# A change to a kernel

A Trainium2 kernel in raw Bass. Each change is traced through the code before it is run; then its result is given, and at the end why.

## The inputs

The reference program's inputs, by name, type and shape:

~~~text
L0_attn_x: float32 [16, 256, 128]
L0_attn_w_qkv: float32 [128, 384]
L0_attn_b_qkv: float32 [384]
L0_attn_w_out: float32 [128, 128]
L0_attn_b_out: float32 [128]
L0_attn_w1_rpe: float32 [1, 32]
L0_attn_b1_rpe: float32 [32]
L0_attn_w2_rpe: float32 [32, 16]
L0_attn_b2_rpe: float32 [16]
L0_ffn_router_weight: float32 [8, 128]
L0_ffn_router_bias: float32 [8]
L0_ffn_gate_up_proj: float32 [8, 128, 512]
L0_ffn_gate_up_bias: float32 [8, 512]
L0_ffn_down_proj: float32 [8, 256, 128]
L0_ffn_down_bias: float32 [8, 128]
L1_attn_qk_w: float32 [128, 256]
L1_attn_qk_b: float32 [256]
L1_attn_v_w: float32 [128, 128]
L1_attn_cproj_w: float32 [128, 128]
L1_attn_resid_gain: float32 [1, 16, 1, 1]
L1_attn_skip_gain: float32 [1, 16, 1, 1]
L1_attn_centre_gain: float32 [1, 16, 1, 1]
L1_ffn_W: float32 [128, 128]
L1_ffn_b: float32 [128]
L1_ffn_V_r: float32 [128, 32]
L1_ffn_C: float32 [128, 32]
~~~

## The kernel

This version passes the check below. Parts that the changes do not touch are left out, as marked.

~~~python
from contextlib import ExitStack
import concourse.bass as bass
from concourse import mybir
ALU = mybir.AluOpType
ACT = mybir.ActivationFunctionType
F32 = mybir.dt.float32
BF16 = mybir.dt.bfloat16
U32 = mybir.dt.uint32
I32 = mybir.dt.int32
AX = mybir.AxisListType
P = 128
B, T, D = 16, 256, 128
H, HD = 16, 8
Q4 = 4
NT = B * T // P
E, I = 8, 256
# ... lines 17 to 20 left out
FLIGHT = 8
SPARE = FLIGHT * P
# ... lines 23 to 28 left out
PARTS = 3
PAIRS = 6
PART_ROWS = ((slice(0, 3), slice(3, 5), slice(5, 6)), (slice(1, 6, 2), slice(0, 5, 4), slice(2, 3)))
PART_DMAS = 6
QROWS = PAIRS * HD
MROW = 96
# ... lines 35 to 47 left out
class Step:
    def __init__(self, k, J=0, period=3, count=B):
        self.k, self.J, self.period, self.count = k, J, period, count
    def n(self, d=0):
        return self.k + d + self.period * self.J
    def turn(self, d=0):
        return (self.k + d) // self.period + self.J
    def has(self, d=0):
        return 0 <= self.k + d < self.count
    def buf(self, d=0):
        return (self.k + d) % self.period
class Shared:
    pass
def build(nc, x_in, w_qkv, b_qkv, w_out, b_out, w1_rpe, b1_rpe, w2_rpe, b2_rpe, router_w, router_b,
          gu_w, gu_b, down_w, down_b, qk_w, qk_b, v_w, cproj_w, resid, skip, centre, f_w, f_b, f_v, f_c,
          consts, rel, out):
    with ExitStack() as ctx:
        def sb(name, shape, dt=F32):
            return ctx.enter_context(nc.sbuf_tensor(name, shape, dt))
        def sem(name):
            return ctx.enter_context(nc.semaphore(name))
        v = Shared()
        v.sem = sem
        v.x_in, v.w_qkv, v.b_qkv, v.w_out, v.b_out, v.w1_rpe = x_in, w_qkv, b_qkv, w_out, b_out, w1_rpe
        v.b1_rpe, v.w2_rpe, v.b2_rpe, v.router_w, v.router_b, v.gu_w = b1_rpe, w2_rpe, b2_rpe, router_w, router_b, gu_w
        v.gu_b, v.down_w, v.down_b, v.qk_w, v.qk_b, v.v_w = gu_b, down_w, down_b, qk_w, qk_b, v_w
        v.cproj_w, v.resid, v.skip, v.centre, v.f_w, v.f_b = cproj_w, resid, skip, centre, f_w, f_b
        v.f_v, v.f_c, v.consts, v.rel, v.out = f_v, f_c, consts, rel, out
        v.ps = ctx.enter_context(nc.psum_tensor("ps", [P, 8, 512], F32))
        v.x = sb("x", [P, NT, D])
        v.rows = sb("rows", [P, NT, D + 2])
        v.gate = v.rows[:, :, 0:D]
        v.xnT = sb("xnT", [P, NT * P])
        v.probs = sb("probs", [P, 8, 1024])
        v.qs = sb("qs", [P, 3, H, T], BF16)
# ... lines 83 to 90 stand in the diff
        v.maskB = sb("maskB", [P, P], BF16)
        v.wqk0 = sb("wqk0", [P, 2, P])
        v.wqk1 = sb("wqk1", [P, 2, P])
        v.wv0 = sb("wv0", [P, P])
        v.wv1 = sb("wv1", [P, 2, P])
        v.wvs = sb("wvs", [P, P])
# ... lines 97 to 100 left out
        v.cols = sb("cols", [P, 8])
# ... lines 102 to 110 left out
        v.xb = sb("xb", [P, T])
        v.qkf = sb("qkf", [P, 2, T])
        v.qkr = sb("qkr", [P, 2, T])
        v.qk3 = sb("qk3", [P, 2, PARTS, T], BF16)
# ... lines 115 to 118 left out
        v.rden = sb("rden", [P, T])
        v.on = sb("on", [P, T])
        v.share = v.cst[:, C_UT:C_UT + T]
        v.cum = sb("cum", [P, T])
        v.yt = sb("yt", [P, T])
        v.stat = sb("stat", [P, 4, NT])
        v.eps = sb("eps", [P, 1])
        v.wgu = v.qs[:, 1:3].rearrange("p b h t -> p (b h t)").bitcast(F32).rearrange("p (e n) -> p e n", e=E)
        v.wdn = v.ks[:, 1].rearrange("p h t -> p (h t)").bitcast(F32).rearrange("p (e c n) -> p e c n", e=E, c=2)
        v.biases = v.tabA[:].rearrange("p h u -> p (h u)")[:, 0:BIASES * P]
        v.w_load, v.b_zero, v.b_load = sem("ex_weights"), sem("ex_bias_zero"), sem("ex_biases")
        v.squares = v.probs[:, 6:8, :].rearrange("p a b -> p (a b)").rearrange("p (t d) -> p t d", d=D)
        v.scratch = v.probs[:, 0:6, :].rearrange("p a b -> p (a b)")
# ... lines 132 to 137 stand in the diff
        setup(nc, v)
        attention(nc, v, 0)
        attention(nc, v, 1, middle(nc, v, experts(nc, v)))
def setup(nc, v):
    sem = v.sem
    ps, cst, x, gate, xnT = v.ps, v.cst, v.x, v.gate, v.xnT
    at = [0]
    def take(n, rows=P):
# ... lines 146 to 151 left out
    wqkv, wqk = take(3 * P), take(2 * P)
    rows = take(6 * P, 1).rearrange("p (a b) -> p a b", b=P)
# ... lines 154 to 171 left out
    w_load = sem("su_weights")
# ... lines 173 to 182 left out
    zeroed = sem("su_zeroed")
# ... lines 184 to 190 left out
    with nc.Block() as block:
# ... lines 192 to 264 left out
        def _(sp):
# ... lines 266 to 296 left out
            for dst, src in loads:
                sp.dma_start(dst, src).then_inc(w_load, 16)
# ... lines 299 to 306 left out
            for i, src in enumerate((v.bias_r, v.bias_f)):
                sp.dma_start((v.tabA, v.tabB)[i][:], bass.AP(src, 1, [[1, P], [REL, H], [1, TAB]])).then_inc(tab_ld[i], 16)
# ... lines 309 to 311 left out
            sp.dma_start(v.slots_in[:, :].rearrange("(t p) d -> p t d", p=P),
                         zero.unsqueeze(1).broadcast_to([P, SLOT_TILES, D + 2])).then_inc(eb_load, 16)
# ... lines 314 to 317 left out
        def _(pool):
            for buf in range(3):
# ... lines 320 to 330 stand in the diff
            nc.vector.memset(v.eps[:], EPS).then_inc(ln, 1)
# ... lines 332 to 338 left out
            nc.vector.tensor_scalar(hid[0:RPE, :], relb, rpc[:, 0:1], rpc[:, 1:2], ALU.mult, ALU.add).then_inc(hidden, 1)
            dve.wait_ge(hidden, 1)
            nc.vector.tensor_scalar(hid[0:RPE, :], hid[0:RPE, :], 0.0, None, ALU.max).then_inc(hidden, 1)
            for i in range(4):
                nc.vector.tensor_copy(w2p[:, 4 * i:4 * i + 4], w2[:, i:H:4]).then_inc(hidden, 1)
            dve.wait_ge(c_load, 16 * 3)
            nc.vector.tensor_copy(v.eyeb[:], eye).then_inc(copied, 1)
            nc.vector.tensor_copy(v.maskA[:], cst[:, C_MA:C_MA + P]).then_inc(copied, 1)
            nc.vector.tensor_copy(v.maskB[:], cst[:, C_MB:C_MB + P]).then_inc(copied, 1)
            nc.vector.tensor_copy(flipb, flip).then_inc(copied, 1)
            dve.wait_ge(bias_mm, 2)
            nc.vector.tensor_copy(brv, ps[0:H, 1, :]).then_inc(bias_cp, 1)
            nc.vector.tensor_copy(bfw, ps[0:H, 0, :]).then_inc(bias_cp, 1)
            layernorm_vector(nc, dve, v, ln, sq, rs, x_load, 1)
            dve.wait_ge(w_load, 16 * W_LOADS)
# ... lines 354 to 478 left out
def pipeline(eng, body, first, loop, rounds, last, period, count):
    for k in range(first, loop):
        body(Step(k, 0, period, count))
    with eng.Fori(0, rounds) as J:
        for r in range(period):
            body(Step(loop + r, J, period, count))
    for k in range(loop + period * rounds, last + 1):
        body(Step(k, 0, period, count))
def experts(nc, v):
    sem = v.sem
    ps, cst, wgu, wdn, biases = v.ps, v.cst, v.wgu, v.wdn, v.biases
    eye = cst[:, C_EYE:C_EYE + P]
    at = [0]
# ... lines 492 to 495 left out
    rows = take(FLIGHT).bitcast(U32)
# ... lines 497 to 511 left out
    dn_full, y_evac = sem("ex_dn_full"), sem("ex_y_evac")
# ... lines 513 to 515 left out
        def body(s):
            if s.has(1):
                b = s.buf(1)
                if s.has(-7):
                    done = 2 * (s.n(-7) + 1)
                    sp.wait_ge(y_evac, done if isinstance(done, int) else sp.snap(sp.to_reg(done)))
                sp.dma_start(xg[:, b, :], v.slots_in[bass.ds(s.n(1) * P, P), :]).then_inc(x_load[b], 16)
# ... lines 523 to 532 left out
        def body(s):
            if s.has():
                e = expert(s, 0)
            if s.has(1):
                b = s.buf(1)
                pe.wait_ge(x_load[b], 16 * (s.turn(1) + 1))
                if s.has(-1):
                    pe.wait_ge(x_evac, s.n(-1) + 1)
                nc.tensor.transpose(ps[:, 2 + b % 2, 0:P], xg[:, b, 0:D], eye).then_inc(x_full, 1)
            if s.has():
                b = s.buf() % 2
                pe.wait_ge(x_evac, s.n() + 1)
                if s.has(-2):
                    pe.wait_ge(clipped, 2 * (s.n(-2) + 1))
                nc.tensor.matmul(ps[:, b, :], xgT[:, b, :], wgu[:, bass.ds(e, 1), :].rearrange("p a n -> p (a n)"),
                                 start=True, stop=False)
                nc.tensor.matmul(ps[:, b, :], onesb, gub[:, bass.ds(e, 1), :].rearrange("p a n -> p (a n)"),
                                 start=False, stop=True).then_inc(gu_full, 1)
            if s.has(-3):
                e3 = expert(s, -3)
            if s.has(-2):
                b = s.buf(-2) % 2
                pe.wait_ge(a_done, s.n(-2) + 1)
                if s.has(-4):
                    pe.wait_ge(a_evac, s.n(-4) + 1)
                for c in range(2):
                    mm = nc.tensor.transpose(ps[:, 4 + b, P * c:P * c + P], ac[:, b, P * c:P * c + P], eye)
                mm.then_inc(a_full, 1)
            if s.has(-3):
                b = s.buf(-3) % 2
                pe.wait_ge(a_evac, s.n(-3) + 1)
                if s.has(-5):
                    pe.wait_ge(y_evac, 2 * (s.n(-5) + 1))
                o = ps[:, 6 + b, 0:D]
                for c in range(2):
                    nc.tensor.matmul(o, acT[:, b, P * c:P * c + P],
                                     wdn[:, bass.ds(e3, 1), c, :].rearrange("p a n -> p (a n)"), start=(c == 0), stop=False)
                nc.tensor.matmul(o, onesb, dnb[:, bass.ds(e3, 1), :].rearrange("p a n -> p (a n)"),
                                 start=False, stop=True).then_inc(dn_full, 1)
        run(pe, body)
    def scalar(act):
        def body(s):
            if s.has(1):
                b = s.buf(1) % 2
                act.wait_ge(x_full, s.n(1) + 1)
                if s.has(-1):
                    act.wait_ge(gu_full, s.n(-1) + 1)
                nc.scalar.activation(xgT[:, b, :], ps[:, 2 + b, 0:P], ACT.Copy).then_inc(x_evac, 1)
            if s.has(-2):
                b = s.buf(-2) % 2
                act.wait_ge(a_full, s.n(-2) + 1)
                if s.has(-4):
                    act.wait_ge(dn_full, s.n(-4) + 1)
                nc.scalar.activation(acT[:, b, :], ps[:, 4 + b, 0:I], ACT.Copy).then_inc(a_evac, 1)
            if s.has():
                b = s.buf() % 2
                act.wait_ge(clipped, 2 * s.n() + 1)
                if s.has(-2):
                    act.wait_ge(glu, s.n(-2) + 1)
                nc.scalar.activation(sg[:, b, :], gt[:, b, :], ACT.Sigmoid, scale=ALPHA).then_inc(sig, 1)
        run(act, body)
    def vector(dve):
        def body(s):
            if s.has():
                b = s.buf() % 2
                dve.wait_ge(gu_full, s.n() + 1)
                if s.has(-2):
                    dve.wait_ge(glu, s.n(-2) + 1)
                    dve.wait_ge(a_done, s.n(-2) + 1)
                nc.vector.tensor_scalar(gt[:, b, :], ps[:, b, 0:I], LIMIT, None, ALU.min).then_inc(clipped, 1)
                nc.vector.tensor_scalar(up[:, b, :], ps[:, b, I:2 * I], LIMIT, -LIMIT, ALU.min, ALU.max
                                        ).then_inc(clipped, 1)
            if s.has(-1):
                b = s.buf(-1) % 2
                dve.wait_ge(glu, s.n(-1) + 1)
                dve.wait_ge(clipped, 2 * (s.n(-1) + 1))
                if s.has(-3):
                    dve.wait_ge(a_full, s.n(-3) + 1)
                nc.vector.scalar_tensor_tensor(ac[:, b, :], up[:, b, :], 1.0, gl[:, b, :], ALU.add, ALU.mult
                                               ).then_inc(a_done, 1)
            if s.has(-3):
                dve.wait_ge(dn_full, s.n(-3) + 1)
                if s.has(-7):
                    dve.wait_ge(y_store[s.buf(-7) % 4], 16 * (2 * s.turn(-7) + s.buf(-7) // 4 + 1))
                b = s.buf(-3)
                nc.vector.tensor_tensor(rows[:, b:b + 1], xg[:, b, D:D + 1], cst[:, C_SPARE + b:C_SPARE + b + 1], ALU.max
                                        ).then_inc(y_evac, 1)
                nc.vector.tensor_scalar(yo[:, b % 4, :], ps[:, 6 + b % 2, 0:D], xg[:, b, D + 1:D + 2], None, ALU.mult
                                        ).then_inc(y_evac, 1)
        run(dve, body)
    def gpsimd(pool):
        def body(s):
            if s.has(-4):
                pool.wait_ge(y_evac, 2 * (s.n(-4) + 1))
            if s.has():
                b = s.buf() % 2
                pool.wait_ge(sig, s.n() + 1)
                if s.has(-2):
                    pool.wait_ge(a_done, s.n(-2) + 1)
                nc.gpsimd.tensor_tensor(gl[:, b, :], gt[:, b, :], sg[:, b, :], ALU.mult).then_inc(glu, 1)
            if s.has(-4):
                b = s.buf(-4)
                nc.gpsimd.indirect_dma_start(v.mixed[:, :], bass.IndirectOffsetOnAxis(ap=rows[:, b:b + 1], axis=0),
                                             yo[:, b % 4, :], None).then_inc(y_store[b % 4], 16)
        run(pool, body)
    return sync, gpsimd, vector, scalar, tensor
def middle(nc, v, before):
    sem = v.sem
    ps, gate, x, xnT, cst, stat = v.ps, v.gate, v.x, v.xnT, v.cst, v.stat
# ... lines 642 to 766 left out
    def tensor(pe, projections):
        before[4](pe)
        def turn(g):
            pe.wait_ge(nrm, 4 * (g + 1))
            if g >= 3:
                pe.wait_ge(trc, g - 2)
            for c in range(4):
                mm = nc.tensor.transpose(ps[:, g % 3, P * c:P * c + P], gate[:, 4 * g + c, :], eye)
            mm.then_inc(tr, 1)
        def product(g):
# ... lines 777 to 781 left out
            for c in range(4):
                t = 4 * g + c
                o = ps[:, 3 + g % 4, D * c:D * c + D]
                mm = nc.tensor.matmul(o, xnT[:, P * t:P * t + P], v.feff[:], start=False, stop=True,
                                      skip_group_check=True)
# ... lines 787 to 797 left out
class Units:
# ... lines 799 to 808 left out
    def before(self, k, pos):
        n = len(self.order) * k + pos - 3
        while n >= 0:
            kk, p = divmod(n, len(self.order))
            kind, j = self.order[p]
            if self.exists(kk, kind):
                return kind, j, kk - k
            n -= 3
        return None
def attention(nc, v, layer, ahead_of=None):
# ... lines 819 to 825 stand in the diff
    bq, bk = (0, 1) if layer == 0 else (3, 4)
    ring = ps[:, 0:6, :].rearrange("p (s b) n -> p s (b n)", s=3)
    od = ps[:, 6, :]
    misc = ps[:, 7, :]
    def sem(name):
        return v.sem(f"l{layer}_{name}")
    full = {"A": sem("a_full"), "B": sem("b_full")}
# ... lines 833 to 841 stand in the diff
    y_evac, mt_evac = sem("y_evac"), sem("mt_evac")
# ... lines 843 to 849 stand in the diff
    if layer == 0:
        sorted_in = sem("sorted_in")
        labelled = sem("labelled")
    else:
        e_full, e_evac, shaped = sem("e_full"), sem("e_evac"), sem("shaped")
# ... lines 855 to 867 stand in the diff
    COUNT = {"QK": 2, "V": 2, "E": 2, "Y": 1, "M": 1}
    def misc_free(eng, s, use):
        at = MISC.index(use)
        for back in range(0, -3, -1):
            for m in reversed(MISC[:at] if back == 0 else MISC):
                if s.has(back + LAG[m]):
                    eng.wait_ge(EVAC[m], COUNT[m] * (s.n(back + LAG[m]) + 1))
                    return
    def heads_of(kind, j):
        if layer == 0:
            return range(4 * (j // 2), 4 * (j // 2) + 4), j % 2, T
        if j < 4:
# ... lines 880 to 886 stand in the diff
            def ahead(*counts):
# ... lines 888 to 908 stand in the diff
                sp.wait_ge(mt_evac, turned)
                sp.dma_start(qs[MROW:MROW + PARTS, b].rearrange("c h (u p) -> c (h u) p", p=P), mT[:]
                             ).then_inc(max_ld[b], 16)
# ... lines 912 to 928 stand in the diff
                sp.wait_ge(v.b_load, 16)
            for b in range(3):
                uses = len(range(b, B, 3))
                sp.wait_ge(max_ld[b], 16 * uses)
# ... lines 933 to 951 stand in the diff
            nc.gpsimd.tensor_tensor(m3[:, 0], m, nothing, ALU.add).then_inc(max_parts, 1)
# ... lines 953 to 955 left out
            nc.gpsimd.tensor_tensor(m3[:, 1], mres[:], nothing, ALU.add).then_inc(max_parts, 1)
# ... lines 957 to 959 left out
        def _(pool):
            if layer == 0:
                for k in range(TOPK):
                    if k:
                        pool.wait_ge(sorted_in, 16 * NT)
                    nc.gpsimd.tensor_copy(v.rows[:, :, D:D + 1], v.rowid[:, k].unsqueeze(2)).then_inc(labelled, 1)
                    nc.gpsimd.tensor_copy(v.rows[:, :, D + 1:D + 2], v.wt[:, k].unsqueeze(2)).then_inc(labelled, 1)
                    pool.wait_ge(labelled, 2 * (k + 1))
                    for t in range(NT):
                        nc.gpsimd.indirect_dma_start(v.slots_in[:, :],
                                                     bass.IndirectOffsetOnAxis(ap=v.place[:, k, t:t + 1], axis=0),
# ... lines 971 to 980 stand in the diff
                    parts_gpsimd(pool, s)
            if layer:
                ahead_of[1](pool)
                pool.wait_ge(v.cleared, 4)
                body(first)
            emit(pool, body)
        @block.vector
        def _(dve):
            def maximum(s, j, slot):
                heads, t, w = heads_of("A", j)
                dve.wait_ge(full["A"], NU * s.n() + j + 1)
                nc.vector.tensor_reduce(mx[:, s.buf(), t, heads[0]:heads[-1] + 1],
                                        ring[:, slot].rearrange("p (h n) -> p h n", n=w), AX.X, ALU.max
                                        ).then_inc(used["A"], 1)
            def add_bias(s, j, slot):
                heads, c, _ = heads_of("B", j)
                off = P * (1 - c)
                dve.wait_ge(full["B"], NU * s.n(-1) + j + 1)
                if s.has(-2):
                    dve.wait_ge(pv_done, NU * s.n(-2) + j + 1)
# ... lines 1001 to 1024 stand in the diff
                nc.vector.tensor_tensor(cum[:], cum[:], v.share, ALU.mult).then_inc(shaped, 1)
                dve.wait_ge(shaped, n + 1)
                nc.vector.tensor_tensor(on[:], on[:], cum[:], ALU.add).then_inc(shaped, 1)
            def maximum_parts(s):
                m = mx[:, s.buf()].rearrange("p t h -> p h t")
                n = 4 * s.n()
                dve.wait_ge(used["A"], NU * (s.n() + 1))
# ... lines 1032 to 1038 left out
                dve.wait_ge(max_parts, n + 3)
                nc.vector.tensor_tensor(m3[:, 2], mres[:], m3[:, 1], ALU.subtract).then_inc(max_parts, 1)
# ... lines 1041 to 1080 stand in the diff
                    nc.vector.memset(v.biases.bitcast(F32), 0.0).then_inc(v.b_zero, 1)
            if layer:
                ahead_of[2](dve)
            emit(dve, body)
# ... lines 1085 to 1103 stand in the diff
                act.wait_ge(v_full, s.n() + 1)
# ... lines 1105 to 1111 stand in the diff
                                         ).then_inc(v_evac, 1)
            def max_rows(s):
                act.wait_ge(mt_full, s.n() + 1)
                if s.has(-1):
                    act.wait_ge(max_ld[s.buf(-1)], 16 * (s.turn(-1) + 1))
                nc.scalar.activation(mT[:], misc[0:PARTS * 2 * H, 0:P // 2].bitcast(BF16), ACT.Copy).then_inc(mt_evac, 1)
            def exponential(s, j, slot):
                if layer == 0:
                    act.wait_ge(used["B"], NU * s.n(-1) + j + 1)
                    nc.scalar.activation(probs[:, j, :], probs[:, j, :], ACT.Exp).then_inc(exp_done, 1)
# ... lines 1122 to 1153 stand in the diff
                ahead_of[3](act, lambda: parts_one(first), lambda: parts_two(first))
                act.wait_ge(v.transposed, G)
            emit(act, body)
        @block.tensor
        def _(pe):
            def batch_tokens(s, d):
                return xnT[:, bass.ds(s.n(d) * T, T)]
            def slot_free(s, pos):
                former = U.before(s.k, pos)
                if former:
                    kind, j, back = former
                    pe.wait_ge(used[kind], NU * s.n(back - (kind == "B")) + j + 1)
            def first_pass(s, pos, j):
                b, o = s.buf(), ring[:, U.slot(s.k, pos)]
                heads, t, w = heads_of("A", j)
                if j == 0:
                    pe.wait_ge(stack_ld[b], 16 * STACK_DMAS * (s.turn() + 1))
                slot_free(s, pos)
                for n, h in enumerate(heads):
                    last = n == len(heads) - 1
                    q = qs[0:MROW, b, h, P * t:P * t + P]
                    at = o[:, w * n:w * n + w]
                    if layer == 0:
# ... lines 1177 to 1180 left out
                        mm = nc.tensor.matmul(at, q, ks[0:MROW, b, h, :], start=False, stop=True, skip_group_check=True)
                    elif w == T:
# ... lines 1183 to 1186 left out
                        mm = nc.tensor.matmul(at, q, ks[0:MROW, b, h, :], start=False, stop=True, skip_group_check=True)
                    else:
# ... lines 1189 to 1191 left out
                        mm = nc.tensor.matmul(at, q, ks[0:MROW, b, h, 0:P], start=False, stop=True, skip_group_check=True)
                    if last:
                        mm.then_inc(full["A"], 1)
            def second_pass(s, pos, j):
                b, o = s.buf(-1), ring[:, U.slot(s.k, pos)]
                heads, c, w = heads_of("B", j)
                if j == 0:
                    pe.wait_ge(max_ld[b], 16 * (s.turn(-1) + 1))
                slot_free(s, pos)
                for n, h in enumerate(heads):
                    k = ks[0:MROW + PARTS, b, h, P * c:P * c + P]
                    at = o[:, w * n:w * n + w]
                    if layer == 0:
                        mm = nc.tensor.matmul(at, k, qs[0:MROW + PARTS, b, h, :], start=(n % 2 == 0), stop=True, skip_group_check=True)
                    elif w == T:
# ... lines 1207 to 1210 left out
                        mm = nc.tensor.matmul(at, k, qs[0:MROW + PARTS, b, h, :], start=False, stop=True, skip_group_check=True)
                    else:
                        if n % 4 == 0:
                            nc.tensor.matmul(o[:, P * n:P * n + 4 * P], eyeb[:], maskB[:].unsqueeze(1).broadcast_to([P, 4, P]),
                                             start=True, stop=False, skip_group_check=True)
                        mm = nc.tensor.matmul(at, k, qs[0:MROW + PARTS, b, h, P:T], start=False, stop=True, skip_group_check=True)
                    if n == len(heads) - 1:
                        mm.then_inc(full["B"], 1)
            def values(s, d, j):
                b = s.buf(d)
                heads, c, w = heads_of("B", j)
# ... lines 1222 to 1248 stand in the diff
                    if s.has(-2):
                        for j in range(LATE, NU):
# ... lines 1251 to 1262 stand in the diff
                        pe.wait_ge(xb_done, s.n() + 1)
                        w = v.wv0[:] if layer == 0 else v.wv1[:, 0, :]
                        for c in range(2):
# ... lines 1266 to 1282 stand in the diff
                        mm.then_inc(y_full, 1)
                    if U.exists(s.k, kind):
                        (first_pass if kind == "A" else second_pass)(s, pos, j)
# ... lines 1286 to 1294 stand in the diff
                    nc.tensor.transpose(misc[0:PARTS * 2 * H, 0:P // 2].bitcast(BF16),
                                        m3[:].rearrange("p c h t -> p (c h t)"), eyeb[:]).then_inc(mt_full, 1)
            if layer:
                ahead_of[4](pe, lambda: projections(first))
            emit(pe, body)
# ... lines 1300 to 1344 left out
~~~

## The check

Each version is built for the chip and then run in the instruction-level simulator with its race detector on. The run must end, and the outputs must be finite and agree with the reference within bounds. A version can fail by a data race, a semaphore race, a deadlock, NaN or inf, wrong values, a read of memory that it has not written, or a refusal by the build. The simulator fills memory that was never written with NaN and refuses most reads of bytes that still belong to an earlier tile.

## Change 1, to the kernel above

~~~diff
--- before.py
+++ after.py
@@ -83,8 +83,11 @@
         v.ks = sb("ks", [P, 3, H, T], BF16)
         v.tabB = sb("tabB", [P, H, TAB])
         v.tabA = sb("tabA", [P, H, TAB], BF16)
-        v.vpad = sb("vpad", [P, 3, 8, 160])
-        v.onespad = sb("onespad", [P, 4, 32])
+        v.vpad = sb("vpad", [P, 3, 8, 128])
+        v.nothing = sb("nothing", [P, 2 * H])
+        v.ev = sb("ev", [P, 2, T])
+        v.raw = sb("raw", [P, T])
+        v.rec = sb("rec", [P, 2 * H])
         v.cst = sb("cst", [P, C_ALL])
         v.eyeb = sb("eyeb", [P, P], BF16)
         v.maskA = sb("maskA", [P, P], BF16)
@@ -132,6 +135,8 @@
         v.bias_f = nc.dram_tensor("bias_f", (H, REL), F32, kind="Internal")
         v.bias_r = nc.dram_tensor("bias_r", (H, REL), BF16, kind="Internal")
         v.parts_d = nc.dram_tensor("parts_d", (3, 2, PAIRS, P, T), BF16, kind="Internal")
+        v.od_d = nc.dram_tensor("od_d", (8, 2, 16, T), F32, kind="Internal")
+        v.rec_d = nc.dram_tensor("rec_d", (H, T), F32, kind="Internal")
         v.bias3_d = nc.dram_tensor("bias3_d", (PARTS, BIASES, P), BF16, kind="Internal")
         v.slots_in = nc.dram_tensor("slots_in", (SLOT_TILES * P, D + 2), F32, kind="Internal")
         v.mixed = nc.dram_tensor("mixed", (SPARE + TOPK * B * T, D), F32, kind="Internal")
@@ -320,11 +325,11 @@
                 nc.gpsimd.memset(v.qs[:, buf].bitcast(F32), 0.0).then_inc(zeroed, 1)
                 nc.gpsimd.memset(v.ks[:, buf].bitcast(F32), 0.0).then_inc(zeroed, 1)
             nc.gpsimd.memset(v.vpad[:], 0.0).then_inc(zeroed, 1)
-            nc.gpsimd.memset(v.onespad[:], 0.0).then_inc(zeroed, 1)
+            nc.gpsimd.memset(v.nothing[:], 0.0).then_inc(zeroed, 1)
             pool.wait_ge(zeroed, 8)
-            for i in range(4):
-                nc.gpsimd.memset(v.onespad[:, i, 8 * i:8 * i + 8], 1.0).then_inc(zeroed, 1)
-            pool.wait_ge(zeroed, 12)
+            nc.gpsimd.memset(v.vpad[:].rearrange("p b c (i w) -> p (b c i) w", w=32)[:, :, HD:2 * HD], 1.0
+                             ).then_inc(zeroed, 1)
+            pool.wait_ge(zeroed, 9)
             nc.gpsimd.memset(v.ks[MROW:P].rearrange("p b h t -> p (b h t)").bitcast(F32), PAIR_OF_MINUS_ONES).then_inc(zeroed, 1)
         @block.vector
         def _(dve):
@@ -819,7 +824,7 @@
     U = Units(8 if layer == 0 else 6)
     NU = U.count
     ps, x, gate, xnT, probs, qs, ks = v.ps, v.x, v.gate, v.xnT, v.probs, v.qs, v.ks
-    cst, vpad, onespad, cols, xb, cum = v.cst, v.vpad, v.onespad, v.cols, v.xb, v.cum
+    vpad, cols, xb, cum, ev, raw, rec = v.vpad, v.cols, v.xb, v.cum, v.ev, v.raw, v.rec
     qkf, qkr, qk3, mx, mres, m3, mT = v.qkf, v.qkr, v.qk3, v.mx, v.mres, v.m3, v.mT
     rden, on, yt, eyeb, maskA, maskB = v.rden, v.on, v.yt, v.eyeb, v.maskA, v.maskB
     wqk, wo = (v.wqk0, v.wo0) if layer == 0 else (v.wqk1, v.wo1)
@@ -833,9 +838,6 @@
     used = {"A": sem("a_used"), "B": sem("b_used")}
     exp_done = sem("exp_done") if layer == 0 else used["B"]
     pv_done = sem("pv_done")
-    if layer:
-        added = sem("added")
-        sum_done = sem("sum_done")
     qk_full, v_full = sem("qk_full"), sem("v_full")
     y_full, mt_full = sem("y_full"), sem("mt_full")
     qk_evac, v_evac = sem("qk_evac"), sem("v_evac")
@@ -843,7 +845,9 @@
     s1_done, r1_done, s2_done, s3_done = sem("s1"), sem("r1"), sem("s2"), sem("s3")
     xb_done = sem("xb")
     max_parts = sem("max_parts")
-    rd_done, on_done = sem("rd"), sem("on")
+    ev_done, rd_done, on_done = sem("ev"), sem("rd"), sem("on")
+    od_st, raw_ld, sum_ld = sem("od_stored"), sem("raw_loaded"), sem("sums_loaded")
+    rec_st, rec_ld = sem("rec_stored"), sem("rec_loaded")
     part_st = [sem(f"part_st{i}") for i in range(3)]
     stack_ld = [sem(f"stack_ld{i}") for i in range(3)]
     max_ld = [sem(f"max_ld{i}") for i in range(3)]
@@ -855,13 +859,14 @@
         fin_done = sem("fin")
         out_st = [sem(f"out_st{i}") for i in range(3)]
     STACK_DMAS = 2
-    first = Step(-1, 0, 3, B)
+    first = Step(-2, 0, 3, B)
     LATE = 2 if layer else 6
-    PROJECT = 10 if layer else 11
-    GROUPS = 4
+    SCALE = 2 if layer else 0
+    INVERT = 7
+    PROJECT = 10 if layer else 8
     LOOP = 3
     MISC = ["QK", "V", "E", "Y", "M"] if layer else ["QK", "V", "Y", "M"]
-    LAG = {"QK": 1, "V": 0, "E": -2, "Y": -2, "M": 0}
+    LAG = {"QK": 2, "V": 0, "E": -3, "Y": -3, "M": 0}
     EVAC = {"QK": qk_evac, "V": v_evac, "Y": y_evac, "M": mt_evac}
     if layer:
         EVAC["E"] = e_evac
@@ -880,7 +885,7 @@
             return range(4 * j, 4 * j + 4), (1 if kind == "A" else 0), T
         return range(8 * (j - 4), 8 * (j - 4) + 8), (0 if kind == "A" else 1), P
     def emit(eng, body):
-        pipeline(eng, body, 0 if layer else -1, LOOP, 4, B + 1, 3, B)
+        pipeline(eng, body, -1 if layer else -2, LOOP, 3, B + 2, 3, B)
     with nc.Block() as block:
         @block.sync
         def _(sp):
@@ -888,21 +893,49 @@
                 return [c if isinstance(c, int) else sp.snap(sp.to_reg(c)) for c in counts]
             def stacks(s):
                 b = s.buf(1)
-                first, second, third, stored, scored = ahead(
-                    s.n(1) + 1, s.n(1) + 1, s.n(1) + 1, 16 * PART_DMAS * (s.turn(1) + 1), NU * (s.n(-2) + 1))
-                for c, made, wait in ((0, s1_done, first), (1, s2_done, second), (2, s3_done, third)):
-                    sp.wait_ge(made, wait)
-                    for a in range(2):
-                        rows = PART_ROWS[a][c]
-                        sp.dma_start(v.parts_d[b, a, rows].rearrange("r p t -> p r t"),
-                                     qk3[:, a, c, :].unsqueeze(1).broadcast_to([P, PARTS - c, T])
-                                     ).then_inc(part_st[b], 16)
+                stored, scored = ahead(16 * PART_DMAS * (s.turn(1) + 1), NU * (s.n(-2) + 1))
                 sp.wait_ge(part_st[b], stored)
                 if s.has(-2):
                     sp.wait_ge(full["B"], scored)
                 for a, stack in ((0, qs), (1, ks)):
                     sp.dma_start(stack[0:QROWS, b].rearrange("r h t -> r (h t)"),
                                  v.parts_d[b, a].rearrange("r (d h) t -> (r d) (h t)", d=HD)).then_inc(stack_ld[b], 16)
+            def parts(s, c):
+                b = s.buf(2)
+                (done,) = ahead(s.n(2) + 1)
+                sp.wait_ge((s1_done, s2_done, s3_done)[c], done)
+                for a in range(2):
+                    sp.dma_start(v.parts_d[b, a, PART_ROWS[a][c]].rearrange("r p t -> p r t"),
+                                 qk3[:, a, c, :].unsqueeze(1).broadcast_to([P, PARTS - c, T])
+                                 ).then_inc(part_st[b], 16)
+            def outputs_out(s):
+                done, loaded = ahead(s.n(-2) + 1, 16 * (s.n(-3) + 1))
+                if s.has(-3):
+                    sp.wait_ge(raw_ld, loaded)
+                sp.wait_ge(ev_done, done)
+                for r in range(2):
+                    sp.dma_start(v.od_d[:, r].rearrange("k d t -> k (d t)"), ev[:, r, :]).then_inc(od_st, 16)
+            def sums_in(s):
+                stored, written = ahead(32 * (s.n(-2) + 1), 16 * (s.n(-3) + 1))
+                sp.wait_ge(od_st, stored)
+                if s.has(-3):
+                    sp.wait_ge(rec_st, written)
+                sp.dma_start(rec[:], bass.AP(v.od_d, HD * T, [[16 * T, H], [2 * H, HD], [1, 2 * H]])).then_inc(sum_ld, 16)
+            def outputs_in(s):
+                (used_up,) = ahead(s.n(-3) + 1)
+                if s.has(-3):
+                    sp.wait_ge(on_done, used_up)
+                sp.dma_start(raw[:], v.od_d[:].rearrange("k r d t -> (k r) d t")[:, 0:HD]).then_inc(raw_ld, 16)
+            def inverses_out(s):
+                done, loaded = ahead(s.n(-2) + 1, 16 * (s.n(-3) + 1))
+                if s.has(-3):
+                    sp.wait_ge(rec_ld, loaded)
+                sp.wait_ge(rd_done, done)
+                sp.dma_start(v.rec_d[:, :].rearrange("h (e t) -> (h e) t", e=HD), rec[:]).then_inc(rec_st, 16)
+            def inverses_in(s):
+                (written,) = ahead(16 * (s.n(-2) + 1))
+                sp.wait_ge(rec_st, written)
+                sp.dma_start(rden[:], v.rec_d[:, :].unsqueeze(1).broadcast_to([H, HD, T])).then_inc(rec_ld, 16)
             def maxima(s):
                 b = s.buf()
                 (turned,) = ahead(s.n() + 1)
@@ -912,17 +945,29 @@
             def body(s):
                 if s.has(1):
                     stacks(s)
+                if s.has(2):
+                    parts(s, 0)
+                if s.has(-2):
+                    outputs_out(s)
+                if s.has(2):
+                    parts(s, 1)
+                if s.has(-2):
+                    sums_in(s)
+                    outputs_in(s)
+                if s.has(2):
+                    parts(s, 2)
+                if s.has(-2):
+                    inverses_out(s)
+                    inverses_in(s)
                 if s.has():
                     maxima(s)
             if layer:
                 ahead_of[0](sp)
-                body(first)
+                for c in range(PARTS):
+                    parts(first, c)
                 sp.wait_ge(v.cleared, 4)
             emit(sp, body)
             if layer == 0:
-                sp.wait_ge(full["B"], NU * (B - 1))
-                sp.dma_start(v.wgu, v.gu_w.rearrange("e h n -> h e n")).then_inc(v.w_load, 16)
-                sp.dma_start(v.wdn, v.down_w.rearrange("e (c i) h -> i e c h", c=2)).then_inc(v.w_load, 16)
                 sp.wait_ge(v.b_zero, 1)
                 sp.dma_start(v.biases[0:PARTS, :], v.bias3_d[:].rearrange("c r n -> c (r n)")).then_inc(v.b_load, 16)
                 sp.wait_ge(v.w_load, 32)
@@ -933,19 +978,14 @@
                 if layer:
                     sp.wait_ge(out_st[b], 16 * uses)
         def rest_one(eng, ops, s):
-            eng.wait_ge(s1_done, s.n(1) + 1)
+            eng.wait_ge(s1_done, s.n(2) + 1)
             ops.tensor_tensor(qkr[:], qkf[:], qk3[:, :, 0, :], ALU.subtract).then_inc(r1_done, 1)
         def rest_two(eng, ops, s):
-            eng.wait_ge(s2_done, s.n(1) + 1)
+            eng.wait_ge(s2_done, s.n(2) + 1)
             ops.tensor_tensor(qk3[:, :, 2, :], qkr[:], qk3[:, :, 1, :], ALU.subtract).then_inc(s3_done, 1)
-        def add_tiles(pool, s, g):
-            pool.wait_ge(pv_done, NU * s.n(-2) + 4 + g // 2 + 1)
-            later = probs[:, g, :].rearrange("p (h t) -> p h t", t=T)[:, :, P:T]
-            second = probs[:, 4 + g // 2, :].rearrange("p (h t) -> p h t", t=P)[:, 4 * (g % 2):4 * (g % 2) + 4, :]
-            nc.gpsimd.tensor_tensor(later, later, second, ALU.add).then_inc(added, 1)
         def parts_gpsimd(pool, s):
             m = mx[:, s.buf()].rearrange("p t h -> p h t")
-            nothing = onespad[:].rearrange("p a b -> p (a b)")[:, 8:8 + 2 * H].rearrange("p (h t) -> p h t", t=2)
+            nothing = v.nothing[:].rearrange("p (h t) -> p h t", t=2)
             n = 4 * s.n()
             pool.wait_ge(used["A"], NU * (s.n() + 1))
             pool.wait_ge(mt_full, s.n(-1) + 1)
@@ -971,10 +1011,7 @@
                                                      v.rows[:, t, :], None).then_inc(sorted_in, 16)
                 pool.wait_ge(sorted_in, 16 * TOPK * NT)
             def body(s):
-                if layer and s.has(-2):
-                    for g in range(GROUPS):
-                        add_tiles(pool, s, g)
-                if s.has(1) and (layer or s.k >= LOOP):
+                if s.has(2) and (layer or s.k >= LOOP):
                     rest_one(pool, nc.gpsimd, s)
                     rest_two(pool, nc.gpsimd, s)
                 if layer == 0 and s.has() and s.k >= LOOP:
@@ -1001,24 +1038,23 @@
                 nc.vector.tensor_tensor(probs[:, j, :].rearrange("p (h n) -> p h n", n=T),
                                         ring[:, slot].rearrange("p (h n) -> p h n", n=T),
                                         v.tabB[:, heads[0]:heads[0] + 4, off:off + T], ALU.add).then_inc(used["B"], 1)
-            def divide(s):
+            def invert(s):
+                dve.wait_ge(sum_ld, 16 * (s.n(-2) + 1))
+                nc.vector.reciprocal(rec[:], rec[:]).then_inc(rd_done, 1)
+            def scale(s):
+                dve.wait_ge(raw_ld, 16 * (s.n(-3) + 1))
+                dve.wait_ge(rec_ld, 16 * (s.n(-3) + 1))
+                if s.has(-4):
+                    dve.wait_ge(y_full, s.n(-4) + 1)
                 if layer == 0:
-                    dve.wait_ge(pv_done, NU * (s.n(-2) + 1))
+                    nc.vector.tensor_tensor(on[:], raw[:], rden[:], ALU.mult).then_inc(on_done, 1)
                 else:
-                    dve.wait_ge(sum_done, GROUPS * (s.n(-2) + 1))
-                nc.vector.reciprocal(rden[:], od[:, T:2 * T]).then_inc(rd_done, 1)
-                dve.wait_ge(rd_done, s.n(-2) + 1)
-                if s.has(-3):
-                    dve.wait_ge(y_full, s.n(-3) + 1)
-                if layer == 0:
-                    nc.vector.tensor_tensor(on[:], od[:, 0:T], rden[:], ALU.mult).then_inc(on_done, 1)
-                else:
-                    nc.vector.scalar_tensor_tensor(on[:], od[:, 0:T], cols[:, 5:6], rden[:], ALU.mult, ALU.mult
+                    nc.vector.scalar_tensor_tensor(on[:], raw[:], cols[:, 5:6], rden[:], ALU.mult, ALU.mult
                                                    ).then_inc(on_done, 1)
             def add_shape(s):
-                dve.wait_ge(e_full, s.n(-2) + 1)
-                dve.wait_ge(on_done, s.n(-2) + 1)
-                n = 2 * s.n(-2)
+                dve.wait_ge(e_full, s.n(-3) + 1)
+                dve.wait_ge(on_done, s.n(-3) + 1)
+                n = 2 * s.n(-3)
                 nc.vector.tensor_tensor_scan(cum[:], v.onesT[:], misc[:, T:2 * T], 0.0, ALU.mult, ALU.add).then_inc(e_evac, 1)
                 nc.vector.tensor_tensor(on[:], misc[:, 0:T], on[:], ALU.add).then_inc(e_evac, 1)
                 dve.wait_ge(e_evac, n + 2)
@@ -1041,40 +1077,37 @@
             def project(s):
                 y = yt[:].rearrange("p (c d) -> p c d", c=2)
                 o = misc[:, 0:T].rearrange("p (c d) -> p c d", c=2)
-                dve.wait_ge(y_full, s.n(-2) + 1)
-                g = gate[:, bass.ds(s.n(-2) * 2, 2), :]
+                dve.wait_ge(y_full, s.n(-3) + 1)
+                g = gate[:, bass.ds(s.n(-3) * 2, 2), :]
                 if layer == 0:
-                    if s.k == 2:
+                    if s.k == 3:
                         dve.wait_ge(sorted_in, 16 * TOPK * NT)
                     nc.vector.tensor_tensor(g, o, v.bo[:].unsqueeze(1).broadcast_to([P, 2, D]), ALU.add).then_inc(y_evac, 1)
                 else:
-                    xt = x[:, bass.ds(s.n(-2) * 2, 2), :]
-                    if s.has(-3):
-                        dve.wait_ge(out_st[s.buf(-3)], 16 * (s.turn(-3) + 1))
+                    xt = x[:, bass.ds(s.n(-3) * 2, 2), :]
+                    if s.has(-4):
+                        dve.wait_ge(out_st[s.buf(-4)], 16 * (s.turn(-4) + 1))
                     nc.vector.tensor_tensor(y, o, g, ALU.mult).then_inc(y_evac, 1)
-                    dve.wait_ge(y_evac, s.n(-2) + 1)
+                    dve.wait_ge(y_evac, s.n(-3) + 1)
                     nc.vector.tensor_tensor(y, xt, y, ALU.add).then_inc(fin_done, 1)
             def body(s):
-                if layer == 0 and s.k == 0:
-                    rest_one(dve, nc.vector, s)
-                    rest_two(dve, nc.vector, s)
                 for pos, (kind, j) in enumerate(U.order):
-                    if layer == 0 and pos == 1 and s.has(-2):
-                        divide(s)
+                    if pos == SCALE and s.has(-3):
+                        scale(s)
                     if U.exists(s.k, kind):
                         (maximum if kind == "A" else add_bias if layer == 0 else lambda *a: None)(s, j, U.slot(s.k, pos))
                     if kind == "A" and j == NU - 1 and s.has() and (layer or s.k < LOOP):
                         maximum_parts(s)
-                    if layer and pos == 4 and s.has(-2):
-                        divide(s)
-                    if layer and pos == 7 and s.has(-2):
+                    if layer and pos == 6 and s.has(-3):
                         add_shape(s)
-                    if layer == 0 and s.has(1):
-                        if pos == 1 and s.k < LOOP and s.k != 0:
+                    if pos == INVERT and s.has(-2):
+                        invert(s)
+                    if layer == 0 and s.has(2):
+                        if pos == 1 and s.k < LOOP:
                             rest_one(dve, nc.vector, s)
-                        if pos == 4 and s.k < LOOP and s.k != 0:
+                        if pos == 4 and s.k < LOOP:
                             rest_two(dve, nc.vector, s)
-                    if pos == PROJECT and s.has(-2):
+                    if pos == PROJECT and s.has(-3):
                         project(s)
                 if layer == 0 and s.k == B:
                     dve.wait_ge(full["A"], NU * B)
@@ -1085,19 +1118,19 @@
         @block.scalar
         def _(act):
             def parts_one(s):
-                act.wait_ge(qk_full, s.n(1) + 1)
-                if s.has():
-                    act.wait_ge(s3_done, s.n() + 1)
+                act.wait_ge(qk_full, s.n(2) + 1)
+                if s.has(1):
+                    act.wait_ge(s3_done, s.n(1) + 1)
                 nc.scalar.activation(qkf[:, 0], misc[:, 0:T], ACT.Identity, bias=cols[:, bq:bq + 1], scale=QSCALE
                                      ).then_inc(qk_evac, 1)
                 nc.scalar.activation(qkf[:, 1], misc[:, T:2 * T], ACT.Identity, bias=cols[:, bk:bk + 1]
                                      ).then_inc(qk_evac, 1)
-                act.wait_ge(qk_evac, 2 * (s.n(1) + 1))
-                if s.has():
-                    act.wait_ge(part_st[s.buf()], 16 * PART_DMAS * (s.turn() + 1))
+                act.wait_ge(qk_evac, 2 * (s.n(2) + 1))
+                if s.has(1):
+                    act.wait_ge(part_st[s.buf(1)], 16 * PART_DMAS * (s.turn(1) + 1))
                 nc.scalar.activation(qk3[:, :, 0, :], qkf[:], ACT.Copy).then_inc(s1_done, 1)
             def parts_two(s):
-                act.wait_ge(r1_done, s.n(1) + 1)
+                act.wait_ge(r1_done, s.n(2) + 1)
                 nc.scalar.activation(qk3[:, :, 1, :], qkr[:], ACT.Copy).then_inc(s2_done, 1)
             def values(s):
                 b = s.buf()
@@ -1105,7 +1138,7 @@
                 if s.has(-3):
                     act.wait_ge(pv_done, NU * (s.n(-3) + 1))
                 pv = misc[:, 0:2 * P].rearrange("p (c n) -> p c n", c=2)
-                dst = vpad[:, b].rearrange("p c (i w) -> p c i w", w=40)
+                dst = vpad[:, b].rearrange("p c (i w) -> p c i w", w=32)
                 for c in range(2):
                     nc.scalar.activation(dst[:, 4 * c:4 * c + 4, :, 0:HD],
                                                pv[:, c, :].rearrange("p (q i d) -> p q i d", q=4, i=4), ACT.Copy
@@ -1122,32 +1155,40 @@
                 else:
                     act.wait_ge(full["B"], NU * s.n(-1) + j + 1)
                     if s.has(-2):
-                        act.wait_ge(sum_done, GROUPS * s.n(-2) + (j + 1 if j < 4 else 2 * (j - 4) + 2))
+                        act.wait_ge(pv_done, NU * s.n(-2) + j + 1)
                     nc.scalar.activation(probs[:, j, :], ring[:, slot], ACT.Exp).then_inc(exp_done, 1)
+            def outputs(s):
+                act.wait_ge(pv_done, NU * (s.n(-2) + 1))
+                if s.has(-3):
+                    act.wait_ge(od_st, 32 * (s.n(-3) + 1))
+                nc.scalar.activation(ev[:].rearrange("p r t -> p (r t)"), od, ACT.Copy).then_inc(ev_done, 1)
             def store(s):
-                b = s.buf(-2)
-                act.wait_ge(fin_done, s.n(-2) + 1)
-                act.dma_start(v.out[bass.ds(s.n(-2), 1)].rearrange("b (c p) d -> p (b c) d", p=P),
+                b = s.buf(-3)
+                act.wait_ge(fin_done, s.n(-3) + 1)
+                act.dma_start(v.out[bass.ds(s.n(-3), 1)].rearrange("b (c p) d -> p (b c) d", p=P),
                              yt[:].rearrange("p (c d) -> p c d", c=2)).then_inc(out_st[b], 16)
             def body(s):
                 if s.has():
                     if s.has(-1):
                         act.wait_ge(v_full, s.n(-1) + 1)
                     nc.scalar.activation(xb[:], xnT[:, bass.ds(s.n() * T, T)], ACT.Copy).then_inc(xb_done, 1)
-                if s.k == 0:
-                    parts_one(s)
-                    parts_two(s)
                 for pos, (kind, j) in enumerate(U.order):
+                    if pos == (0 if layer else 1) and s.has(-2):
+                        outputs(s)
                     if kind == "B" and U.exists(s.k, kind):
                         exponential(s, j, U.slot(s.k, pos))
-                    if pos == 1 and s.has(1) and s.k != 0:
+                    if pos == 1 and s.has(2):
                         parts_one(s)
-                    if pos == 4 and s.has(1) and s.k != 0:
+                    if pos == 4 and s.has(2):
                         parts_two(s)
                     if pos == 4 and s.has():
                         values(s)
-                if layer and s.has(-2):
+                if layer and s.has(-3):
                     store(s)
+                if layer == 0 and s.k == B:
+                    act.wait_ge(full["B"], NU * (B - 1))
+                    act.dma_start(v.wgu, v.gu_w.rearrange("e h n -> h e n")).then_inc(v.w_load, 16)
+                    act.dma_start(v.wdn, v.down_w.rearrange("e (c i) h -> i e c h", c=2)).then_inc(v.w_load, 16)
                 if s.has():
                     max_rows(s)
             if layer:
@@ -1222,27 +1263,20 @@
                 if j == 0:
                     pe.wait_ge(v_evac, COUNT["V"] * (s.n(d) + 1))
                     if s.has(d - 1):
-                        pe.wait_ge(on_done, s.n(d - 1) + 1)
+                        pe.wait_ge(ev_done, s.n(d - 1) + 1)
                 pe.wait_ge(exp_done, NU * s.n(d) + j + 1)
                 t0 = 0 if w == T else P
-                for what in range(2 if layer == 0 else 1):
-                    for n, h in enumerate(heads):
-                        i, q = h // 4, h % 4
-                        lhs = vpad[:, b, 4 * c + q, 32 * i:32 * i + 32] if what == 0 else onespad[:, i, :]
-                        mm = nc.tensor.matmul(od[32 * q:32 * q + 32, T * what + t0:T * what + T], lhs,
-                                              probs[:, j, w * n:w * n + w], start=(j == 0 and what == 0 and i == 0),
-                                              stop=(j == NU - 1), skip_group_check=True)
+                for n, h in enumerate(heads):
+                    i, q = h // 4, h % 4
+                    at = 32 * i - 16 * (i // 2)
+                    mm = nc.tensor.matmul(od[32 * q:32 * q + 32, T * (i % 2) + t0:T * (i % 2) + T],
+                                          vpad[:, b, 4 * c + q, at:at + 32], probs[:, j, w * n:w * n + w],
+                                          start=(j == 0 and i == 0), stop=(j == NU - 1), skip_group_check=True)
                 mm.then_inc(pv_done, 1)
-            def sums(s, g):
-                pe.wait_ge(added, GROUPS * s.n(-2) + g + 1)
-                for q in range(4):
-                    mm = nc.tensor.matmul(od[32 * q:32 * q + 32, T:2 * T], onespad[:, g, :], probs[:, g, T * q:T * q + T],
-                                          start=False, stop=(g == GROUPS - 1), skip_group_check=True)
-                mm.then_inc(sum_done, 1)
             def projections(s):
                 misc_free(pe, s, "QK")
                 for a in range(2):
-                    mm = nc.tensor.matmul(misc[:, T * a:T * a + T], wqk[:, a, :], batch_tokens(s, 1), start=True, stop=True)
+                    mm = nc.tensor.matmul(misc[:, T * a:T * a + T], wqk[:, a, :], batch_tokens(s, 2), start=True, stop=True)
                 mm.then_inc(qk_full, 1)
             def body(s):
                 def last_values():
@@ -1251,12 +1285,10 @@
                             values(s, -2, j)
                 if layer:
                     last_values()
-                if s.k == 0:
-                    projections(s)
                 for pos, (kind, j) in enumerate(U.order):
                     if layer == 0 and pos == 1:
                         last_values()
-                    if pos == 1 and s.has(1) and s.k != 0:
+                    if pos == 1 and s.has(2):
                         projections(s)
                     if pos == 4 and s.has():
                         misc_free(pe, s, "V")
@@ -1266,17 +1298,17 @@
                             mm = nc.tensor.matmul(misc[:, P * c:P * c + P], xb[:, P * c:P * c + P], w,
                                                   start=True, stop=True)
                         mm.then_inc(v_full, 1)
-                    if layer and pos == 7 and s.has(-2):
+                    if layer and pos == 6 and s.has(-3):
                         misc_free(pe, s, "E")
-                        nc.tensor.matmul(misc[:, 0:T], v.wvs[:], batch_tokens(s, -2), start=True, stop=True)
-                        nc.tensor.matmul(misc[:, T:2 * T], v.wv1[:, 1, :], batch_tokens(s, -2), start=True, stop=True
+                        nc.tensor.matmul(misc[:, 0:T], v.wvs[:], batch_tokens(s, -3), start=True, stop=True)
+                        nc.tensor.matmul(misc[:, T:2 * T], v.wv1[:, 1, :], batch_tokens(s, -3), start=True, stop=True
                                          ).then_inc(e_full, 1)
-                    if pos == PROJECT and s.has(-2):
+                    if pos == PROJECT and s.has(-3):
                         misc_free(pe, s, "Y")
                         if layer:
-                            pe.wait_ge(shaped, 2 * (s.n(-2) + 1))
+                            pe.wait_ge(shaped, 2 * (s.n(-3) + 1))
                         else:
-                            pe.wait_ge(on_done, s.n(-2) + 1)
+                            pe.wait_ge(on_done, s.n(-3) + 1)
                         for c in range(2):
                             mm = nc.tensor.matmul(misc[:, D * c:D * c + D], on[:, P * c:P * c + P], wo[:],
                                                   start=True, stop=True)
@@ -1286,9 +1318,6 @@
                     if kind == "B" and j >= 3 and j % 2 and j - 2 < LATE and s.has(-1):
                         values(s, -1, j - 3)
                         values(s, -1, j - 2)
-                    if layer and pos == 4 and s.has(-2):
-                        for g in range(GROUPS):
-                            sums(s, g)
                 if s.has():
                     misc_free(pe, s, "M")
                     pe.wait_ge(max_parts, 4 * (s.n() + 1))
~~~

### Trace

1. Hunks in order.
- `vpad` shrinks to 128 columns and `onespad` goes. `nothing`, `ev`, `raw`, `rec` arrive, with DRAM `od_d` and `rec_d`.
- Setup memsets: `zeroed` now counts 8, 9, 10.
- Attention unpacks other names; `added` and `sum_done` go; `ev`, `rd`, `od_stored`, `raw_loaded`, `sums_loaded`, `rec_stored` and `rec_loaded` are the semaphores.
- Constants: `first` is step -2, lags are QK 2, E/Y -3, and `emit` ends at B+2 with 3 rounds and `LOOP = 3`.
- SP: `parts` is split, and six transfers carry outputs and sums.
- Pool: `add_tiles` goes and the rests use lag 2.
- DVE: `divide` becomes `invert` and `scale`; `project` and `add_shape` move to lag -3.
- ACT: `outputs` is added, `store` moves to lag -3, and the expert weight loads move here.
- PE: `values` uses one matmul per head into `od`, `sums` goes, and projections use lag 2.

2. Space. Old `vpad` plus `onespad` is 15360 + 512 = 15872 bytes per partition. New is 12288 + 128 + 2048 + 1024 + 128 = 15616. SBUF use falls.

3. Ones and padding. The vpad view has 3·8·4 = 96 groups of 32 columns, with ones at 8:16 of each; ACT `values` writes 0:8 of each group, so the ones survive. `at = 32 * i - 16 * (i // 2)` gives 0, 32, 48, 80. For i=2, columns 48..63 are zeros, 64..71 values and 72..79 ones, so output rows 16..31 carry the data. For i=3, 80..111 stays inside 128. Head 4i+q therefore lands at partition 32q + 16(i//2) + d, columns T(i%2).

4. Does `start=(j == 0 and i == 0)` clear too much? At j=0 all four heads have i=0, one in each quadrant q. Each clears its bank × quadrant once. Later groups find clear bits in the second half and overwrite, then add, which is the rule the Trainium skill's PSUM page gives. Layer 1 j=0 is also i=0, and j=4 writes only T half P:T with start False. Old `od` contents are protected by `pe.wait_ge(ev_done, s.n(d - 1) + 1)`.

5. Layout through DRAM. `ev` partition 16k+d goes to `od_d[k, r, d]`, with k = 2q + i//2 and r = i%2. `raw` takes row (2k+r)·8 + d = 32q + 8i + d, the old `on` order. `rec` starts at offset 8T, a sums row, with steps 16T, 32, 1 over 16·8·32 elements; all are in bounds. `rec_d` gets [h, 32e + t] and `rden` broadcasts it over d. Values agree. The transfers pair unequal shapes with equal counts, as `mT` to `qs[MROW:...]` already does with a 3-D view against a 2-D one; the builder's exact rule is not printed.

6. Semaphores in setup: six memsets plus `vpad` plus `nothing` make 8, then 9, and the `ks` memset makes 10. Any other waiter would be in left-out lines. Uses of `cst` or `onespad` in left-out attention lines cannot be seen either.

7. Could layer 0 stall? At step k PE does `last_values` at pos 1, ACT does `outputs` at pos 1 and then `parts_one`, and SP goes from `parts(s, 0)` to `outputs_out`. ACT's `outputs` needs `od_st` of batch k-3, stored one step before. `parts(s, 1)` needs pos 4 work, `sums_in` needs `od_st`, and DVE `invert` at pos 7 follows. `outputs_in` needs `on_done` of k-3, made by `scale` at pos 0 from loads sent at step k-1. No cycle appears. Step -2 begins with `projections`, where nothing has used `misc`; step -1 finds QK at lag 1 and waits `qk_evac` 2.

8. Reuse of the new buffers. `ev` is rewritten after `od_st` 32·(n(-3)+1). `rec` is refilled after `rec_st`. `rden` is refilled after SP has waited `on_done` for k-3. `od_d` is rewritten after `raw_ld`, and its sums read ended before `rd_done`, which SP waited for. These tests use `s.has(-3)`, true at k=3, so the loop emits them.

9. Tests with -4. In `pipeline`, steps 3..11 are `Step(3 + r, J)` with J = 0..2, and `has` reads only `self.k + d`. At r=0, `s.has(-4)` is 0 <= -1, false, for all J: real steps 3, 6, 9. At step 3 there is no batch -1 and nothing is owed. At steps 6 and 9 a former batch (2 and 5) exists and its wait is missing. Two places use it: `scale` and layer 1 `project`.

10. `scale` at step 6 overwrites `on` without `y_full` for batch 2. DVE's own `project` at step 5 executed `dve.wait_ge(y_full, s.n(-3) + 1)`, that is 3, earlier on the same queue. PE's reads of `on` for batch 2 had ended by then, so this one is covered by that line.

11. `project` in layer 1 at step 6. ACT's `store` at step 5 waited `fin_done` 3 and issued `act.dma_start(v.out[...], yt[:]...).then_inc(out_st[b], 16)` with b = buf(-3) = 2. DVE at step 6 then runs `nc.vector.tensor_tensor(y, o, g, ALU.mult)` into the same `yt`. The wait that orders them is `dve.wait_ge(out_st[s.buf(-4)], 16 * (s.turn(-4) + 1))`, 16 on `out_st[2]`, behind `if s.has(-4)`, which is not emitted for this body.

12. Does something else carry that completion? `out_st` is otherwise waited only by SP after the whole emit. `fin_done` precedes the DMA's issue and says nothing of its reading. `y_full`, `on_done` and `y_evac` come from compute, and ACT never waits for its store. The DMA page makes the completion semaphore the proof that a transfer has ended; issuing it proves nothing. So the read of `yt` by batch 2's store and the write for batch 3 are unordered; the same happens at step 9 with batch 5. At r=1, k=4: has(-4) holds, buf 0, turn 0+J, correct. At k=12 the straight step waits 48 on `out_st[2]`, also correct. In the version before the change the test was `has(-3)`, true at k=3, so moving the lag to -4 with `LOOP` left at 3 opened this hole.

13. Remaining places. `misc_free` at k=3 finds M at -1 for QK, QK for V, V for E, E or V for Y, and Y at -3 for M, each true. `if s.k == 3` now repeats a constant wait on `sorted_in`, harmless. ACT's expert loads at k=16 wait `full["B"]` for batch 14 and write only `qs` buffers 1, 2 and `ks` buffer 1, while batch 15 uses buffer 0. Layer 1's peeled `parts(first, c)`, `projections(first)` and `parts_one(first)` all address batch 0.

14. Weighing. Layer 0 shows no fault in the printed lines, and layer 1 reaches step 6 with no wait between the output store reading `yt` and DVE overwriting it. The missing order is static, so the race detector should report it. The doubts are unseen uses of removed names and the unequal DMA shapes. The forecast is a data race on `yt`.

Verdict before the run: it fails with a data race (chance of passing: 6 in 100).

### Result

The version failed with a data race.

~~~text
RaceCondition: Single-core race (core 0)
WRITE(yt) without proper synchronization with prior op READ(yt) that updates l1_out_st2 to 16, but this WRITE only waited on l1_out_st2 >= 0. The prior op is SDMA packets on HWDGE queue of Activation (qActDynamicHW) engines 0,1,2,3,4,5,6,7,8,9,10,11,12,13,14,15 (#3 on engine 0).
Prior Instruction I-6641 : ACT DMACopy out=[dt.float32@out_0_dram_set:R[Activation_tmp_6639][[128, 128], [16384, 2], [1, 128]], R64[Activation_bcreg1_lo:Activation_bcreg1_hi]] in=[dt.float32@yt_set:[[256, 128], [128, 2], [1, 128]], R64[Activation_bcreg1_lo:Activation_bcreg1_hi]] queue=qActDynamicHW mode=Copy oob_is_err=True cce_op=AluOpType.bypass single_packet=False ant_dge_precooked=True  update:S[l1_out_st2]+=16
Current Instruction I-5576 : DVE TensorTensor out=[dt.float32@yt_set:[[256, 128], [1, 256]]] in=[dt.float32@ps_set+3584:[[4096, 128], [1, 256]], dt.float32@rows_set:R[DVE_tmp_5581][[4160, 128], [130, 2], [1, 128]]] op=AluOpType.mult  update:S[l1_y_evac]++1
~~~

## Trying a fix

Steps 9, 11 and 12 of the trace found this fault. The message's READ(yt) is the ACT store I-6641, adding to `l1_out_st2`; its WRITE(yt) is the DVE multiply I-5576 with update `l1_y_evac`. The reported `>= 0` against 16 is the wait dropped because `s.has(-4)` is false at `k = 3`.

~~~diff
--- before.py
+++ after.py
@@ -865,5 +865,5 @@
     INVERT = 7
     PROJECT = 10 if layer else 8
-    LOOP = 3
+    LOOP = 4
     MISC = ["QK", "V", "E", "Y", "M"] if layer else ["QK", "V", "Y", "M"]
     LAG = {"QK": 2, "V": 0, "E": -3, "Y": -3, "M": 0}
~~~

The loop then emits `k` 4 to 6 for steps 4 to 12, and `has(-4)` holds in all three bodies, so `project` and `scale` both get their waits. Steps 13 to 18 follow straight, and the emitted body count stays 15. Step 3 of layer 0 moves its rests and maxima to DVE, as step 2 has them; the handover to Pool at step 4 still passes through `s3_done` and `mt_full`. The remaining risk is a fault the race hid, or a left-out line. Chance of passing: 86 in 100.

The patched version passed the check.

The pass confirms that order between the store and the next write of `yt` cures the fault; the patched version was not run on a chip. Nothing of the change is undone. Layer 0's step 3 gives up Pool's help: its rests and maxima go to DVE. The forecast's "body count stays 15" holds for layer 0; layer 1 emits 14 in both versions. `scale` gets its wait from the same line, a part that no run tested alone.

## Why change 1 failed

A build-time guard that tests `self.k + d` and ignores `J` decides for every round of the loop at once, so it must be true at the loop's first step wherever a later round owes the wait. The rule comes from `has` and `pipeline`. Before the change the guard was `s.has(-3)`, true at k = 3. The Trainium skill's DMA page makes the full completion semaphore the proof that a transfer has ended, so a chip has no order here either.

The trace in hindsight. The forecast was right and the cause is the one reported. Steps 9, 11 and 12 decided it, and they hold. Step 10's gap, the missing `y_full` wait in `scale`, is covered by `project` at step 5, and the patched version emits that wait as well. The two doubts left open, unseen uses of removed names and the DMAs of unequal shapes, are settled: the failing version built and ran into layer 1, and the patched version, which keeps both, passed the check. Step 6 of the trace rested in part on left-out lines.

To carry over. When a pipeline's lag grows, check every build-time guard such as `s.has(-4)` at the first step of the rolled loop. A guard false there removes its wait from that body in every round. Where no other wait gives the order, start the loop no earlier than the deepest such lag, or emit the wait without the guard if its count is zero in the round that owes nothing.
